# A change to a kernel

A Trainium2 kernel in Tile. Each change is traced through the code before it is run; then its result is given, and at the end why.

## The inputs

The reference program's inputs, by name, type and shape:

~~~text
x: float32 [4, 512, 512]
ctx_2048: float32 [4, 512, 512]
mask_Bx1xS2_ff0: float32 [4, 1, 512]
L0_attn_W_in: float32 [512, 1536]
L0_attn_b_in: float32 [1536]
L0_attn_W_out: float32 [512, 512]
L0_attn_b_out: float32 [512]
L0_attn_gamma: float32 [512]
L0_attn_beta: float32 [512]
L0_ffn_W_q: float32 [512, 128]
L0_ffn_keys: float32 [2, 64, 64]
L0_ffn_down_embed: float32 [1024, 512]
L0_ffn_up_embed: float32 [1024, 512]
L0_ffn_gate_w: float32 [512, 2048]
L0_ffn_up_w: float32 [512, 2048]
L0_ffn_down_w: float32 [2048, 512]
~~~

## The kernel

This version passes the check below. Lines that stand in the diff are not repeated here, as marked.

~~~python
from contextlib import ExitStack
import numpy as np
import concourse.bass as bass
import concourse.tile as tile
from concourse import mybir
from concourse.masks import make_identity
from concourse._compat import with_exitstack
F32 = mybir.dt.float32
FPR = mybir.dt.float32r
BF = mybir.dt.bfloat16
I32 = mybir.dt.int32
U32 = mybir.dt.uint32
AF = mybir.ActivationFunctionType
ALU = mybir.AluOpType
AX = mybir.AxisListType
TC = dict(schedule_with_timeline_sim=True)
B, S, D = 4, 512, 512
P = 128
NT = S // P
KC = D // P
FF = 2048
NPAIR = FF // 256
NKEY = 64
TOPK = 8
# ... lines 25 to 31 stand in the diff
def kernel_body(
    ctx: ExitStack,
    tc: tile.TileContext,
    x: bass.AP,
    ctx_in: bass.AP,
    mask: bass.AP,
    w_in: bass.AP,
    b_in: bass.AP,
    w_out: bass.AP,
    b_out: bass.AP,
    gamma: bass.AP,
    beta: bass.AP,
    w_q: bass.AP,
    keys: bass.AP,
    table: bass.AP,
    gate_w: bass.AP,
    up_w: bass.AP,
    down_w: bass.AP,
    trig: bass.AP,
    out: bass.AP,
):
    nc = tc.nc
    ve, sc, gp, pe = nc.vector, nc.scalar, nc.gpsimd, nc.tensor
    def pool(name, bufs, **kw):
        return ctx.enter_context(tc.tile_pool(name=name, bufs=bufs, **kw))
    const = pool("const", 1)
    xp = pool("xp", 1)
    wm = pool("wm", 12)
    ot = pool("ot", 11)
    raw = pool("raw", 2)
    xtp = pool("xtp", 4)
    xh = pool("xh", 4)
    vp = pool("vp", 2)
    yq = pool("yq", 2)
    qb = pool("qb", 2)
    qt = pool("qt", 2)
    yt = pool("yt", 8)
    bm = pool("bm", 1)
    sm = pool("sm", 3)
    psA = pool("psA", 4, space=bass.MemoryType.PSUM)
    psB = pool("psB", 2, space=bass.MemoryType.PSUM)
    psC = pool("psC", 2, space=bass.MemoryType.PSUM)
    cnt = [0]
    def T(pl, shape, dt=F32, tag="t"):
        cnt[0] += 1
        import sys
        fr = sys._getframe(1)
        if fr.f_code.co_name in ("acc",):
            fr = fr.f_back
        loc = fr.f_locals
        lab = fr.f_code.co_name + "".join(f"_{k}{loc[k]}" for k in ("b", "p", "t", "f", "c", "kc", "pr") if isinstance(loc.get(k), int))
        return pl.tile(shape, dt, tag=tag, name=f"{lab}_{tag}{cnt[0]}")
    def acc(pl):
        return T(pl, [P, 512])
    X = [[T(xp, [P, D], F32, f"x{b}_{t}") for t in range(NT)] for b in range(B)]
    def load_x(b):
        for t in range(NT):
            nc.sync.dma_start(X[b][t], x[b, t * P : (t + 1) * P, :])
    w_in_r = w_in.rearrange("(k p) f -> p k f", p=P)
    w_out_r = w_out.rearrange("(h k p) f -> h p k f", h=2, p=P)
    def split(dst_hi, dst_lo, src, lo_eng):
        h = sc.copy(dst_hi, src)
        lo_eng.tensor_tensor(dst_lo, src, f32(dst_hi), ALU.subtract)
        return h
    load_x(0)
    in_raw = {}
    def load_in(c):
        r = T(ot, [P, KC, 256])
        nc.sync.dma_start(r, w_in_r[:, :, c * 256 : (c + 1) * 256])
        in_raw[c] = r
    load_in(2)
    gcol = T(const, [P, KC], F32, "gcol")
    bcol = T(const, [P, KC], F32, "bcol")
    qcol = T(const, [P, 12], F32, "qcol")
    with nc.allow_non_contiguous_dma(reason="small columns"):
        nc.scalar.dma_start(gcol, gamma.rearrange("(k p) -> p k", p=P))
        nc.scalar.dma_start(bcol, beta.rearrange("(k p) -> p k", p=P))
        nc.scalar.dma_start(qcol, b_in.rearrange("(k p) -> p k", p=P))
    load_in(3)
    load_in(4)
    load_in(5)
    load_x(1)
    trg = T(ot, [P, 2, S])
    nc.sync.dma_start(trg, trig.rearrange("p (c s) -> p c s", c=2))
    load_in(0)
# ... lines 117 to 122 stand in the diff
    ident = T(const, [P, P], F32, "ident")
    make_identity(nc, ident)
    identb = T(const, [P, P], BF, "identb")
    gp.tensor_copy(identb, ident)
    mhalf = T(const, [P, 8], F32, "mhalf")
    gp.memset(mhalf, -0.5)
    ones = T(const, [P, P], F32, "ones")
    gp.memset(ones, 1.0)
    iota8 = T(const, [P, TOPK], F32, "iota8")
    for m in range(TOPK):
        gp.memset(iota8[:, m : m + 1], float(m))
    amx = T(const, [P, B * NT], F32, "amx")
    amc = T(const, [P, 2 * B], F32, "amc")
    sc_col = T(const, [P, 8], F32, "sccol")
    WI = {}
    def split_in(c, eng):
        h, l = T(wm, [P, KC, 256], FPR), T(wm, [P, KC, 256], FPR)
        split(h, l, in_raw[c], eng)
        WI[c] = (h, l)
    def w_in_chunk(c):
        h, l = WI[c // 2]
        cs = slice((c % 2) * P, (c % 2 + 1) * P)
        return [(h[:, k, cs], l[:, k, cs]) for k in range(KC)]
    oh, ol = [None] * KC, [None] * KC
    gates = {}
    def gate(inst, key):
        if key in gates:
            tc.add_manual_dep(
                getattr(inst, "ins", inst),
                gates[key],
                mybir.DependencyInfo(mybir.DependencyClass.NoSync, mybir.DependencyReason.DATA),
                reason="slots",
            )
    def mark(inst, key):
        gates[key] = getattr(inst, "ins", inst).name
    def load_wout():
        for h2 in range(2):
            r = T(raw, [P, 2, 512])
            nc.sync.dma_start(r, w_out_r[h2])
            h, l = T(ot, [P, 2, 512], FPR), T(ot, [P, 2, 512], FPR)
            gate(split(h, l, r, gp), "kv1")
            for j in range(2):
                oh[2 * h2 + j] = h[:, j, :]
                ol[2 * h2 + j] = l[:, j, :]
    def mm3(ps, triples, start=True, stop=True):
        n = len(triples)
        last = None
        for i, (lh, ll, rh, rl) in enumerate(triples):
            pe.matmul(ps, lh, rh, start=start and i == 0, stop=False)
            pe.matmul(ps, lh, rl, start=False, stop=False)
            last = pe.matmul(ps, ll, rh, start=False, stop=stop and i == n - 1)
        return last
    def stats(mv, src):
        st = T(sm, [P, 6], F32, "st")
        ve.bn_stats(st, src)
        ve.bn_aggr(mv, st)
    def rstd(rs, var, n):
# ... lines 180 to 222 stand in the diff
        xn = ln_state[b][2]
        ps = acc(psC)
        for t in range(NT):
            pe.transpose(ps[:, t * P : (t + 1) * P], xn[t][:, kc * P : (kc + 1) * P], ident)
        v = T(vp, [P, S])
        sc.activation(v, ps, AF.Identity, bias=bcol[:, kc : kc + 1], scale=gcol[:, kc : kc + 1])
        sc.copy(XTh[b][:, kc, :], v)
        ve.tensor_tensor(XTl[b][:, kc, :], v, f32(XTh[b][:, kc, :]), ALU.subtract)
    KV = {}
    def kv_chunk(b, w, c):
        ps = acc(psA)
        ch = 4 * (w + 1) + c
        wc = w_in_chunk(ch)
        last = mm3(
            ps, [(wc[k][0], wc[k][1], XTh[b][:, k, :], XTl[b][:, k, :]) for k in range(KC)]
        )
        if c % 2 == 0:
            KV[b, w, c // 2] = T(ot, [P, 2, S])
        bias = qcol[:, ch : ch + 1]
        last = sc.activation(KV[b, w, c // 2][:, c % 2, :], ps, AF.Identity, bias=bias)
        q = T(yt, [P, S])
        sc.activation(q, ps, AF.Square, bias=bias)
        if c == 0:
            KV[b, w] = q
        else:
# ... lines 248 to 254 stand in the diff
                pe.matmul(
                    pss[:, w * NT + t : w * NT + t + 1],
                    KV[b, w][:, t * P : (t + 1) * P],
                    ones[:, 0:1],
                    start=True,
                    stop=True,
                )
        ss = T(sm, [P, 8], F32, "ss")
# ... lines 263 to 268 stand in the diff
        ve.tensor_tensor(
            dg,
            ident.unsqueeze(1).broadcast_to([P, NT, P]),
            r4.unsqueeze(2).broadcast_to([P, NT, P]),
            ALU.mult,
# ... lines 274 to 296 stand in the diff
        ve.tensor_scalar(am[:, 0:2], am[:, 0:2], 0.25, 0.5, ALU.mult, ALU.add)
        ve.tensor_scalar(am[:, 2:4], am[:, 2:4], 0.5, 0.5, ALU.mult, ALU.add)
        Acol[b] = am
    YT = {}
    def q_chunk(b, c):
        ps = acc(psB)
        wc = w_in_chunk(c)
        mm3(ps, [(wc[k][0], wc[k][1], XTh[b][:, k, :], XTl[b][:, k, :]) for k in range(KC)])
        y = T(yq, [P, S])
        ve.tensor_scalar(y, ps, qcol[:, c : c + 1], Acol[b][:, c : c + 1], ALU.add, ALU.mult)
        h, l = T(yt, [P, S], FPR), T(yt, [P, S], FPR)
        sc.copy(h, y)
        i = gp.tensor_tensor(l, y, f32(h), ALU.subtract)
        YT.setdefault(b, []).append((h, l))
        return i
    OP = {}
    def out_mm(b, t, ks):
        if t not in OP:
            OP[t] = acc(psA)
        cs = slice(t * P, (t + 1) * P)
        mm3(
            OP[t],
            [(YT[b][k][0][:, cs], YT[b][k][1][:, cs], oh[k], ol[k]) for k in ks],
# ... lines 320 to 338 stand in the diff
        ve.reciprocal(m1, m1)
# ... lines 340 to 352 stand in the diff
        i = sc.activation(y, src, AF.Copy, scale=sc_col[:, col : col + 1])
        m = T(xh, [P, 512])
        sc.activation(m, y, AF.Copy, scale=float(2.0**20))
        mi = m.bitcast(I32)
        ve.tensor_scalar(mi, mi, 0x7F800000, 0x00400000, ALU.bitwise_and, ALU.bitwise_or)
        ve.scalar_tensor_tensor(y, m, 1.5 * 2.0**14, y, ALU.max, ALU.add)
# ... lines 359 to 381 stand in the diff
            nc.sync.dma_start(mk, mask[b].broadcast_to([P, D]))
            CQ[b, "m"] = mk
# ... lines 384 to 425 stand in the diff
                [
                    (h[:, k, fs], l[:, k, fs], XTh[b][:, k, :], XTl[b][:, k, :])
                    for k in range(KC)
                ],
            )
            pss.append(ps)
        s = T(vp, [P, S])
        sc.activation(s, pss[0], AF.Silu)
        hh = T(yq, [P, S])
        ve.tensor_tensor(hh, s, pss[1], ALU.mult)
        h, l = T(yt, [P, S], FPR), T(yt, [P, S], FPR)
        sc.copy(h, hh)
        ve.tensor_tensor(l, hh, f32(h), ALU.subtract)
# ... lines 439 to 445 stand in the diff
            cs = slice(t * P, (t + 1) * P)
            mm3(
                ACCS[b][t],
                [(hl[0][:, cs], hl[1][:, cs], wh[:, j, :], wl[:, j, :])],
# ... lines 450 to 480 stand in the diff
            v8 = lambda tl, c: tl[:, c : c + 64].rearrange("p (a k) -> p a k", k=8)
            v16 = lambda tl: tl[:, 0:128].rearrange("p (a t k) -> p a t k", t=2, k=8)
            R[p] = dict(
                m8=v16(fb),
                i8=v16(ub),
                s8=v8(fb, 128),
                e=v8(fb, 192),
                uf=v8(fb, 256),
                xf=v8(fb, 320),
                sel=(v8(fb, 384), v8(fb, 448)),
                pk=v8(ub, 128),
                u=v8(ub, 192),
            )
        r = R[p]
        ps = acc(psC)
        for tt in range(4):
            T8 = half * 4 + tt
            for t in range(2):
                z = Z[p + 2 * t].rearrange("p j h -> p (j h)")
                pe.matmul(
                    ps[:, (tt * 2 + t) * 64 : (tt * 2 + t + 1) * 64],
                    z[:, T8 * P : (T8 + 1) * P],
                    keyT[:, t, :],
                    start=True,
                    stop=True,
                )
        s = T(vp, [P, 4, 2, 64])
        sc.copy(s, ps.rearrange("p (a t k) -> p a t k", a=4, t=2))
        for tt in range(4):
            T8 = half * 4 + tt
            for t in range(2):
                ve.max(r["m8"][:, T8, t, :], s[:, tt, t, :])
                ve.max_index(r["i8"][:, T8, t, :], r["m8"][:, T8, t, :], s[:, tt, t, :])
    def route_topk(p, half):
        r = R[p]
        al = T(xh, [P, 4, 8, 8])
        for tt in range(4):
            T8 = half * 4 + tt
            ve.tensor_tensor(
                al[:, tt],
                r["m8"][:, T8, 0, :].unsqueeze(2).broadcast_to([P, 8, 8]),
                r["m8"][:, T8, 1, :].unsqueeze(1).broadcast_to([P, 8, 8]),
                ALU.add,
            )
            flat = al[:, tt].rearrange("p a b -> p (a b)")
            ve.max(r["s8"][:, T8, :], flat)
            ve.max_index(r["pk"][:, T8, :], r["s8"][:, T8, :], flat)
    def route_finish(p):
        r = R[p]
        s8 = r["s8"]
        ix, sel = r["e"], r["sel"]
        for t, (op, a) in enumerate(((ALU.logical_shift_right, 3), (ALU.bitwise_and, 7))):
            u, uf, xf, so = r["u"], r["uf"], r["xf"], r["sel"][t]
            ve.tensor_scalar(u, r["pk"], a, None, op)
            ve.tensor_copy(uf, u)
            ve.tensor_copy(xf, r["i8"][:, :, t, :])
            oh8 = T(xh, [P, 8, 8, 8])
            ve.tensor_tensor(
                oh8.rearrange("p a k m -> p (a k) m"),
                uf.rearrange("p a k -> p (a k)").unsqueeze(2).broadcast_to([P, 64, 8]),
                iota8.unsqueeze(1).broadcast_to([P, 64, 8]),
                ALU.is_equal,
            )
            ve.tensor_tensor(oh8, oh8, xf.unsqueeze(2).broadcast_to([P, 8, 8, 8]), ALU.mult)
            ve.tensor_reduce(so, oh8, AX.X, ALU.add)
        ve.scalar_tensor_tensor(ix, sel[0], float(NKEY), sel[1], ALU.mult, ALU.add)
        idx = T(const, [P, 8, 8], U32, f"idx_{p}")
        ve.tensor_copy(idx, ix)
        near, far = r["uf"], r["xf"]
        ve.tensor_scalar(near, ix, float(NEXP - 1), None, ALU.is_lt)
        e = r["sel"][0]
        ve.tensor_tensor(e, s8, s8[:, :, 0:1].broadcast_to([P, 8, 8]), ALU.subtract)
        sc.activation(e, e, AF.Exp)
        sm8 = T(sm, [P, 8], F32, "sm8")
        ve.tensor_reduce(sm8, e, AX.X, ALU.add)
        ve.reciprocal(sm8, sm8)
        w = T(const, [P, 8, 9], F32, f"w_{p}")
        ve.tensor_tensor(e, e, sm8.unsqueeze(2).broadcast_to([P, 8, 8]), ALU.mult)
        ve.tensor_tensor(w[:, :, 0:8], e, near, ALU.mult)
        ve.tensor_tensor(far, e, w[:, :, 0:8], ALU.subtract)
        ve.tensor_reduce(w[:, :, 8:9], far, AX.X, ALU.add)
        R[p] = (w, idx)
    EX = {}
    G = []
    LAST = {}
    def load_last():
        g = T(ot, [P, 2 * D])
        nc.sync.dma_start(g, table[NEXP - 1 : NEXP, :].broadcast_to([P, 2 * D]))
        LAST["g"] = g
    def make_gather():
        for _ in range(6):
            g = T(ot, [P, 2 * D])
            gate(gp.memset(g, 0.0), "q3")
            G.append(g)
    def expert_gather(b, t, k):
        _, idx = R[b // 2]
        i = (b % 2) * 4 + t
        n = EX.get("n", 0)
        EX["n"] = n + 1
        g = G[n % 6]
        gp.indirect_dma_start(
            out=g,
            out_offset=None,
            in_=table,
            in_offset=bass.IndirectOffsetOnAxis(ap=idx[:, i, k : k + 1], axis=0),
            bounds_check=NEXP - 2,
# ... lines 587 to 740 stand in the diff
    "mask_Bx1xS2_ff0",
    "L0_attn_W_in",
    "L0_attn_b_in",
    "L0_attn_W_out",
    "L0_attn_b_out",
    "L0_attn_gamma",
    "L0_attn_beta",
    "L0_ffn_W_q",
    "L0_ffn_keys",
    "table",
    "L0_ffn_gate_w",
    "L0_ffn_up_w",
    "L0_ffn_down_w",
    "trig",
]
_OUTS = [((4, 512, 512), "float32")]
def _layout(inputs):
    a = {k: np.asarray(v) for k, v in inputs.items()}
    rot = D // 2
    perm = np.concatenate([np.arange(0, rot, 2), np.arange(1, rot, 2), np.arange(rot, D)])
    cols = np.concatenate([perm, D + perm, 2 * D + perm])
    a["L0_attn_W_in"] = a["L0_attn_W_in"][:, cols]
    a["L0_attn_b_in"] = a["L0_attn_b_in"][cols]
    a["L0_attn_W_out"] = a["L0_attn_W_out"][perm, :]
    a["table"] = np.concatenate([a.pop("L0_ffn_down_embed"), a.pop("L0_ffn_up_embed")], axis=1)
    inv = np.float32(1) / np.power(10000.0, np.arange(0, rot, 2) / rot).astype(np.float32)
    ang = (np.arange(S, dtype=np.float32)[:, None] * inv[None, :]).astype(np.float64)
    a["trig"] = np.concatenate([np.cos(2 * ang).T, np.sin(2 * ang).T], axis=1).astype(np.float32)
    return a
def kernel(**inputs):
    import concourse.bacc as _bacc
    import concourse.tile as _tile
    from concourse.bass_utils import run_bass_kernel_spmd as _run
    data = _layout(inputs)
    nc = _bacc.Bacc("TRN2", target_bir_lowering=False, num_devices=1)
    arrays, args = {}, []
    for name in _INS:
        a = np.ascontiguousarray(data[name])
        arrays[f"in_{name}_dram"] = a
        args.append(
            nc.dram_tensor(
                f"in_{name}_dram", a.shape, mybir.dt.from_np(a.dtype), kind="ExternalInput"
            ).ap()
        )
    for i, (shape, dtype) in enumerate(_OUTS):
        args.append(
            nc.dram_tensor(
                f"out_{i}_dram", shape, mybir.dt.from_np(np.dtype(dtype)), kind="ExternalOutput"
            ).ap()
        )
    with _tile.TileContext(nc, **TC) as tc:
        kernel_body(tc, *args)
    r = _run(nc, [arrays], core_ids=[0])
    return r.results[0]["out_0_dram"]
~~~

## The check

Each version is built for the chip and then run in the instruction-level simulator with its race detector on. The run must end, and the outputs must be finite and agree with the reference within bounds. A version can fail by a data race, a semaphore race, a deadlock, NaN or inf, wrong values, a read of memory that it has not written, or a refusal by the build. The simulator fills memory that was never written with NaN and refuses most reads of bytes that still belong to an earlier tile. Tile gives a tile its slot at its first write; tiles of one tag take their slots in the order in which the code first writes them, while other ready work may be reordered; a deadlock over slots is found when the kernel is built.

## Change 1, to the kernel above

~~~diff
--- before.py
+++ after.py
@@ -25,7 +25,7 @@
 NEXP = 1024
 LN_EPS = 1e-5
 FP8_MAX = 448.0
-HP = 150
+HP = 0
 def f32(ap):
     return ap.bitcast(F32)
 @with_exitstack
@@ -117,6 +117,8 @@
     load_in(1)
     bo = T(bm, [P, D])
     nc.sync.dma_start(bo, b_out.rearrange("(o f) -> o f", o=1).broadcast_to([P, D]))
+    wq = T(const, [P, KC, P], F32, "wq")
+    nc.sync.dma_start(wq, w_q.rearrange("(k p) f -> p k f", p=P))
     keyT = T(const, [P, 2, NKEY], F32, "keyT")
     for h in range(2):
         nc.sync.dma_start(keyT[h * 64 : (h + 1) * 64], keys.rearrange("t d k -> d t k"))
@@ -180,43 +182,38 @@
         v = T(sm, [P, n], F32, f"vpe{n}")
         ve.tensor_scalar(v, var, LN_EPS, None, ALU.add)
         gp.tensor_tensor(rs, v, mhalf[:, 0:n], ALU.pow)
-    def layernorm(dst, src):
+    LN = {}
+    def ln_a(key, src):
         mv = T(sm, [P, 2], F32, "mv")
         stats(mv, src)
         rs = T(sm, [P, 1], F32, "rs")
         rstd(rs, mv[:, 1:2], 1)
+        LN[key] = (mv, rs)
+    def ln_b(key, dst, src):
+        mv, rs = LN.pop(key)
         ve.tensor_scalar(dst, src, mv[:, 0:1], rs, ALU.subtract, ALU.mult)
-    def transpose_split(tiles, dst_hi, dst_lo, col):
-        for i, src in enumerate(tiles):
-            ps = acc(psC)
-            for kc in range(KC):
-                pe.transpose(ps[:, kc * P : (kc + 1) * P], src[:, kc * P : (kc + 1) * P], ident)
-            c0 = (col + i) * P
-            psv = ps.rearrange("p (k c) -> p k c", k=KC)
-            sc.copy(dst_hi[:, :, c0 : c0 + P], psv)
-            ve.tensor_tensor(
-                dst_lo[:, :, c0 : c0 + P], psv, f32(dst_hi[:, :, c0 : c0 + P]), ALU.subtract
-            )
     XTh, XTl = [None] * B, [None] * B
     ln_state = {}
-    def ln1_tile(b, t):
-        if t == 0:
+    def ln1_a(b, ts):
+        if b not in ln_state:
             ln_state[b] = (
                 T(sm, [P, NT, 2], F32, "mv4"),
                 T(sm, [P, NT], F32, "rs4"),
                 [T(xh, [P, D]) for _ in range(NT)],
             )
         mv, rs, xn = ln_state[b]
-        stats(mv[:, t, :], X[b][t])
-        if t % 2 == 1:
-            rstd(rs[:, t - 1 : t + 1], mv[:, t - 1 : t + 1, 1], 2)
-            for u in (t - 1, t):
-                ve.tensor_scalar(
-                    xn[u], X[b][u], mv[:, u, 0:1], rs[:, u : u + 1], ALU.subtract, ALU.mult
-                )
-    def ln1_bias(b):
-        for t in range(NT):
-            gp.tensor_tensor(X[b][t], X[b][t], bo, ALU.add)
+        for t in ts:
+            stats(mv[:, t, :], X[b][t])
+        t0, n = ts[0], len(ts)
+        rstd(rs[:, t0 : t0 + n], mv[:, t0 : t0 + n, 1], n)
+    def ln1_b(b, ts):
+        mv, rs, xn = ln_state[b]
+        for t in ts:
+            ve.tensor_scalar(
+                xn[t], X[b][t], mv[:, t, 0:1], rs[:, t : t + 1], ALU.subtract, ALU.mult
+            )
+    def ln1_bias(b, t):
+        gp.tensor_tensor(X[b][t], X[b][t], bo, ALU.add)
     def ln1_transpose(b, kc):
         if kc == 0:
             XTh[b], XTl[b] = T(xtp, [P, KC, S], FPR), T(xtp, [P, KC, S], FPR)
@@ -248,7 +245,8 @@
             gp.tensor_tensor(KV[b, w], KV[b, w], q, ALU.add)
         return last
     Acol = {}
-    def a_chain(b):
+    CH = {}
+    def chain_a(b):
         pss = acc(psC)
         for w in range(2):
             for t in range(NT):
@@ -263,6 +261,9 @@
         ve.tensor_copy(ss, pss[:, 0:8])
         rr = T(sm, [P, 8], F32, "rr")
         gp.tensor_tensor(rr, ss, mhalf, ALU.pow)
+        CH[b] = rr
+    def chain_b(b):
+        rr = CH[b]
         r4 = T(sm, [P, NT], F32, "r4")
         ve.tensor_tensor(r4, rr[:, 0:NT], rr[:, NT : 2 * NT], ALU.mult)
         dg = T(yq, [P, NT, P])
@@ -274,23 +275,31 @@
         )
         psr = acc(psC)
         pe.matmul(psr, ones, dg.rearrange("p t c -> p (t c)"), start=True, stop=True)
-        rb = psr.unsqueeze(1).broadcast_to([P, 2, S])
+        CH[b] = psr
+    def chain_c(b):
+        rb = CH[b].unsqueeze(1).broadcast_to([P, 2, S])
         K0, K2, V0, V2 = KV[b, 0, 0], KV[b, 0, 1], KV[b, 1, 0], KV[b, 1, 1]
-        am = T(sm, [P, 8], F32, "am")
         ve.tensor_tensor(K0, K0, rb, ALU.mult)
         xc = T(ot, [P, 2, S])
         gp.tensor_tensor(xc[:, 0, :], K0[:, 0, :], V0[:, 1, :], ALU.mult)
         gp.tensor_tensor(xc[:, 1, :], K0[:, 1, :], V0[:, 0, :], ALU.mult)
         gp.tensor_tensor(xc[:, 0, :], xc[:, 0, :], xc[:, 1, :], ALU.add)
         ve.tensor_tensor(K2, K2, rb, ALU.mult)
-        def ttr(o, i0, i1, a):
-            ve.tensor_tensor_reduce(o, i0, i1, 1.0, 0.0, ALU.mult, ALU.add, am[:, a : a + 1])
+        CH[b] = (xc, T(sm, [P, 8], F32, "am"))
+    def ttr(b, o, i0, i1, a):
+        am = CH[b][1]
+        ve.tensor_tensor_reduce(o, i0, i1, 1.0, 0.0, ALU.mult, ALU.add, am[:, a : a + 1])
+    def chain_d(b):
+        K0, K2, V2 = KV[b, 0, 0], KV[b, 0, 1], KV[b, 1, 1]
         for j in range(2):
-            ttr(V2[:, j, :], K2[:, j, :], V2[:, j, :], 2 + j)
-        ttr(V0, K0, V0, 4)
+            ttr(b, V2[:, j, :], K2[:, j, :], V2[:, j, :], 2 + j)
+    def chain_e(b):
+        xc, am = CH[b]
+        K0, V0 = KV[b, 0, 0], KV[b, 1, 0]
+        ttr(b, V0, K0, V0, 4)
         ve.tensor_tensor(V0[:, 0, :], V0[:, 0, :], V0[:, 1, :], ALU.subtract)
-        ttr(V0[:, 0, :], V0[:, 0, :], trg[:, 0, :], 5)
-        ttr(xc[:, 0, :], xc[:, 0, :], trg[:, 1, :], 6)
+        ttr(b, V0[:, 0, :], V0[:, 0, :], trg[:, 0, :], 5)
+        ttr(b, xc[:, 0, :], xc[:, 0, :], trg[:, 1, :], 6)
         ve.tensor_tensor(am[:, 5:6], am[:, 5:6], am[:, 6:7], ALU.subtract)
         ve.tensor_tensor(am[:, 0:1], am[:, 4:5], am[:, 5:6], ALU.add)
         ve.tensor_tensor(am[:, 1:2], am[:, 4:5], am[:, 5:6], ALU.subtract)
@@ -320,19 +329,26 @@
             start=ks[0] == 0,
             stop=ks[-1] == KC - 1,
         )
-    def out_fin(b, t):
+    def out_a(b, t):
         ps = OP.pop(t)
         xt = X[b][t]
         ve.scalar_tensor_tensor(xt, xt, 2.0, ps, ALU.mult, ALU.add)
-        layernorm(xt, xt)
+        ln_a((b, t), xt)
+    def out_b(b, t):
+        xt = X[b][t]
+        ln_b((b, t), xt, xt)
         ve.tensor_reduce(
             amx[:, b * NT + t : b * NT + t + 1], xt, AX.X, ALU.max, apply_absolute_value=True
         )
-    def global_max(col_dst, src, bias):
+    GM = {}
+    def gmax_a(src):
         m = T(sm, [P, 1], F32, "gm")
         ve.tensor_reduce(m, src, AX.X, ALU.max)
         ps = acc(psC)
         pe.transpose(ps[0:1, 0:P], m, ident)
+        GM["p"] = ps
+    def gmax_b():
+        ps = GM["p"]
         m1 = T(sm, [1, 1], F32, "gm1")
         ve.tensor_reduce(m1, ps[0:1, 0:P], AX.X, ALU.max)
         ve.tensor_scalar(m1, m1, 1e-12, None, ALU.max)
@@ -340,13 +356,11 @@
         ve.tensor_scalar(m1, m1, FP8_MAX, None, ALU.mult)
         ps2 = acc(psC)
         pe.matmul(ps2[:, 0:1], ones[0:1, :], m1, start=True, stop=True)
-        ve.tensor_copy(sc_col[:, col_dst : col_dst + 1], ps2[:, 0:1])
+        GM["q"] = ps2
+    def gmax_c(c):
+        ve.tensor_copy(sc_col[:, c : c + 1], GM["q"][:, 0:1])
         ve.tensor_scalar(
-            sc_col[:, col_dst + 1 : col_dst + 2],
-            sc_col[:, col_dst : col_dst + 1],
-            float(2.0**20),
-            None,
-            ALU.mult,
+            sc_col[:, c + 1 : c + 2], sc_col[:, c : c + 1], float(2.0**20), None, ALU.mult
         )
     def quantize(dst, src, col):
         y = T(yq, [P, 512])
@@ -359,23 +373,22 @@
         ve.scalar_tensor_tensor(dst, m, 1.5 * 2.0**14, y, ALU.max, ALU.subtract, reverse1=True)
         return i
     ctx_r = ctx_in.rearrange("b (k p) f -> b p k f", p=P)
-    def ctx_amax(b):
-        for h in range(2):
-            r = T(raw, [P, 2, 512])
-            nc.sync.dma_start(r, ctx_r[b, :, 2 * h : 2 * h + 2, :])
-            ve.tensor_reduce(
-                amc[:, 2 * b + h : 2 * b + h + 1], r, AX.XY, ALU.max, apply_absolute_value=True
-            )
+    def ctx_amax(b, h):
+        r = T(raw, [P, 2, 512])
+        nc.sync.dma_start(r, ctx_r[b, :, 2 * h : 2 * h + 2, :])
+        ve.tensor_reduce(
+            amc[:, 2 * b + h : 2 * b + h + 1], r, AX.XY, ALU.max, apply_absolute_value=True
+        )
     CQ = {}
-    def ctx_quant(b):
-        cq = T(ot, [P, KC, 512], BF)
-        for h in range(2):
-            r = T(raw, [P, 2, 512])
-            nc.sync.dma_start(r, ctx_r[b, :, 2 * h : 2 * h + 2, :])
-            for j in range(2):
-                gate(quantize(cq[:, 2 * h + j, :], r[:, j, :], 2), "kv3")
-        CQ[b] = cq
-    def cross_tile(b, t, first):
+    def ctx_quant(b, k):
+        if k == 0:
+            CQ[b] = T(ot, [P, KC, 512], BF)
+        if k % 2 == 0:
+            CQ["r"] = T(raw, [P, 2, 512])
+            nc.sync.dma_start(CQ["r"], ctx_r[b, :, k : k + 2, :])
+        gate(quantize(CQ[b][:, k, :], CQ["r"][:, k % 2, :], 2), "kv3")
+    CT = {}
+    def c_quant(b, t):
         xt = X[b][t]
         if t == 0:
             mk = T(bm, [P, D])
@@ -384,42 +397,70 @@
         q = T(qb, [P, D], BF)
         quantize(q, xt, 0)
         gp.tensor_tensor(xt, xt, CQ[b, "m"], ALU.add)
+        CT[b, t] = q
+    def c_mm(b, t, pool=None):
+        xt = X[b][t]
+        q = CT.pop((b, t))
         pst = T(psC, [P, KC, P], BF)
         for k in range(KC):
             pe.transpose(pst[:, k, :], q[:, k * P : (k + 1) * P], identb)
         qT = T(qt, [P, KC, P], BF)
         sc.copy(qT, pst)
-        ps = acc(psB if first else psC)
+        ps = acc(pool or psC)
         for k in range(KC):
             pe.matmul(ps, qT[:, k, :], CQ[b][:, k, :], start=k == 0, stop=k == KC - 1)
         ve.scalar_tensor_tensor(xt, ps, sc_col[:, 4:5], xt, ALU.mult, ALU.add)
-        layernorm(xt, xt)
-    def x2t_tile(b, t):
+        ln_a((b, t), xt)
+    def c_norm(b, t):
+        ln_b((b, t), X[b][t], X[b][t])
+    def x2_transpose(b, t, build, q, pool=None):
+        src = X[b][t]
+        ps = acc(pool or psC)
+        for kc in range(KC):
+            pe.transpose(ps[:, kc * P : (kc + 1) * P], src[:, kc * P : (kc + 1) * P], ident)
+        psv = ps.rearrange("p (k c) -> p k c", k=KC)
+        if build:
+            if t == 0:
+                XTh[b], XTl[b] = T(xtp, [P, KC, S], FPR), T(xtp, [P, KC, S], FPR)
+            cs = slice(t * P, (t + 1) * P)
+            hi = XTh[b][:, :, cs]
+            sc.copy(hi, psv)
+            ve.tensor_tensor(XTl[b][:, :, cs], psv, f32(hi), ALU.subtract)
+        if q:
+            xf = T(vp, [P, KC, P])
+            sc.copy(xf, psv)
+            query(b, t, xf)
+    Z = {}
+    def query(b, t, xf):
+        ps = acc(psC)
+        for k in range(KC):
+            pe.matmul(ps[:, 0:P], wq[:, k, :], xf[:, k, :], start=k == 0, stop=k == KC - 1)
         if t == 0:
-            XTh[b], XTl[b] = T(xtp, [P, KC, S], FPR), T(xtp, [P, KC, S], FPR)
-        transpose_split([X[b][t]], XTh[b], XTl[b], t)
+            Z[b] = T(ot, [P, S, 2])
+            gp.memset(Z[b], 0.0)
+        for h in range(2):
+            hs = slice(h * 64, (h + 1) * 64)
+            sc.copy(Z[b][hs, t * P : (t + 1) * P, h], ps[hs, 0:P])
     gate_r = gate_w.rearrange("(k p) f -> p k f", p=P)
     up_r = up_w.rearrange("(k p) f -> p k f", p=P)
     down_r = down_w.rearrange("(f p) d -> p f d", p=P)
     WP = {}
-    def load_pair(key, pr):
-        tiles = []
+    def load_w(key, pr, w):
         fs = slice(pr * 256, (pr + 1) * 256)
-        for src in (gate_r[:, :, fs], up_r[:, :, fs], down_r[:, 2 * pr : 2 * pr + 2, :]):
-            shp = [P] + [int(s) for s in src.shape[1:]]
-            r = T(raw, shp)
-            nc.sync.dma_start(r, src)
-            h, l = T(wm, shp, FPR), T(wm, shp, FPR)
-            gate(split(h, l, r, gp), "kv3")
-            tiles.append((h, l))
-        WP[key, pr] = tiles
+        src = (gate_r[:, :, fs], up_r[:, :, fs], down_r[:, 2 * pr : 2 * pr + 2, :])[w]
+        shp = [P] + [int(v) for v in src.shape[1:]]
+        r = T(raw, shp)
+        nc.sync.dma_start(r, src)
+        h, l = T(wm, shp, FPR), T(wm, shp, FPR)
+        gate(split(h, l, r, gp), "kv3")
+        WP[key, pr, w] = (h, l)
     ACCS = {}
     def mlp_gu(b, f):
         pr, j = f // 2, f % 2
         fs = slice(j * P, (j + 1) * P)
         pss = []
         for w in range(2):
-            h, l = WP[b, pr][w]
+            h, l = WP[b, pr, w]
             ps = acc(psB)
             mm3(
                 ps,
@@ -439,7 +480,7 @@
         return h, l
     def mlp_down(b, f, hl):
         pr, j = f // 2, f % 2
-        wh, wl = WP[b, pr][2]
+        wh, wl = WP[b, pr, 2]
         if f == 0:
             ACCS[b] = [acc(psA) for _ in range(NT)]
         for t in range(NT):
@@ -450,31 +491,15 @@
                 start=f == 0,
                 stop=f == 2 * NPAIR - 1,
             )
-    def final_tile(b, t):
+    def final_a(b, t):
         xt = X[b][t]
         ve.tensor_tensor(xt, xt, ACCS[b][t], ALU.add)
+        ln_a((b, t), xt)
+    def final_b(b, t):
         o = T(xh, [P, D])
-        layernorm(o, xt)
+        ln_b((b, t), o, X[b][t])
         nc.sync.dma_start(out[b, t * P : (t + 1) * P, :], o)
-    WQ = {}
-    Z = {}
     R = {}
-    def load_wq():
-        r = T(raw, [P, KC, P])
-        nc.sync.dma_start(r, w_q.rearrange("(k p) f -> p k f", p=P))
-        h, l = T(yt, [P, KC, P], FPR), T(yt, [P, KC, P], FPR)
-        split(h, l, r, gp)
-        WQ["w"] = (h, l)
-    def query(b):
-        h, l = WQ["w"]
-        ps = acc(psC)
-        mm3(ps, [(h[:, k, :], l[:, k, :], XTh[b][:, k, :], XTl[b][:, k, :]) for k in range(KC)])
-        z = T(ot, [P, S, 2])
-        gp.memset(z, 0.0)
-        for h in range(2):
-            hs = slice(h * 64, (h + 1) * 64)
-            sc.copy(z[hs, :, h], ps[hs, :])
-        Z[b] = z
     def route_scores(p, half):
         if half == 0:
             fb, ub = T(xh, [P, 512]), T(xh, [P, 512], U32)
@@ -587,154 +612,210 @@
             oob_is_err=False,
         )
         EX[b, t, k] = g
-    def expert_group(b, t, gi):
+    def expert_dots(b, t, gi):
         w = R[b // 2][0]
         i = (b % 2) * 4 + t
         EX[b, t, 8] = LAST["g"]
         dots = T(sm, [P, 3], F32, "dots")
-        xt = X[b][t]
-        ks = range(3 * gi, 3 * gi + 3)
-        for j, k in enumerate(ks):
+        for j in range(3):
+            k = 3 * gi + j
             g = EX[b, t, k]
-            junk = EX["junk"] if k == 8 else g[:, 0:D]
+            junk = T(vp, [P, D]) if k == 8 else g[:, 0:D]
             ve.tensor_tensor_reduce(
-                junk, xt, g[:, 0:D], 1.0, 0.0, ALU.mult, ALU.add, dots[:, j : j + 1]
+                junk, X[b][t], g[:, 0:D], 1.0, 0.0, ALU.mult, ALU.add, dots[:, j : j + 1]
             )
         ew = T(sm, [P, 3], F32, "ew")
         sc.activation(ew, dots, AF.Silu)
-        ve.tensor_tensor(ew, ew, w[:, i, 3 * gi : 3 * gi + 3], ALU.mult)
+        gp.tensor_tensor(ew, ew, w[:, i, 3 * gi : 3 * gi + 3], ALU.mult)
+        EX[b, t, "w"] = ew
+    def expert_axpy(b, t, gi):
+        ew = EX[b, t, "w"]
+        xt = X[b][t]
         if gi == 0:
             EX["acc"] = T(xh, [P, D])
         a = EX["acc"]
-        for j, k in enumerate(ks):
-            src = xt if k == 0 else a
-            dst = xt if k == 8 else a
+        for j in range(3):
+            k = 3 * gi + j
             ve.scalar_tensor_tensor(
-                dst, EX[b, t, k][:, D:], ew[:, j : j + 1], src, ALU.mult, ALU.add
-            )
-    def expert_junk(b, t):
-        EX["junk"] = T(vp, [P, D])
+                xt if k == 8 else a,
+                EX[b, t, k][:, D:],
+                ew[:, j : j + 1],
+                xt if k == 0 else a,
+                ALU.mult,
+                ALU.add,
+            )
     split_in(2, ve)
-    for t in range(NT):
-        ln1_tile(0, t)
+    ln1_a(0, [0, 1])
+    ln1_a(0, [2, 3])
+    ln1_b(0, [0, 1, 2, 3])
     for kc in range(KC):
         ln1_transpose(0, kc)
     split_in(3, ve)
     split_in(4, gp)
     split_in(5, gp)
     gp.tensor_scalar(bo, bo, 0.5, None, ALU.mult)
+    def do(side, i):
+        for fn, *args in side.get(i, []):
+            fn(*args)
     def kv(b, side):
         for i in range(8):
             last = kv_chunk(b, i // 4, i % 4)
-            if i < len(side):
-                side[i]()
+            do(side, i)
         mark(last, f"kv{b}")
-        a_chain(b)
-    def qout(b, side):
-        ln1_bias(b)
+    def qout(b, side, oside):
         for c in range(NT):
             i = q_chunk(b, c)
+            do(side, c)
         mark(i, f"q{b}")
         for t in range(NT):
             out_mm(b, t, range(0, KC - 1))
-            if t < len(side):
-                side[t]()
+            do(oside, t)
         for t in range(NT):
             out_mm(b, t, range(KC - 1, KC))
-            out_fin(b, t)
-    ln = lambda b: [lambda t=t: ln1_tile(b, t) for t in range(NT)]
-    xt_ = lambda b: [lambda k=k: ln1_transpose(b, k) for k in range(KC)]
-    kv(0, ln(1) + xt_(1))
+            out_a(b, t)
+            if t > 0:
+                out_b(b, t - 1)
+            do(oside, NT + t)
+        out_b(b, NT - 1)
+    def merge(*ds):
+        r = {}
+        for d in ds:
+            for k, v in d.items():
+                r.setdefault(k, []).extend(v)
+        return r
+    def ln_side(b, i0):
+        return {
+            i0: [(ln1_a, b, [0, 1])],
+            i0 + 1: [(ln1_a, b, [2, 3])],
+            i0 + 2: [(ln1_b, b, [0, 1])],
+            i0 + 3: [(ln1_b, b, [2, 3])],
+        }
+    def xt_side(b, i0):
+        return {i0 + k: [(ln1_transpose, b, k)] for k in range(KC)}
+    def bias_side(b, i0):
+        return {i0 + t: [(ln1_bias, b, t)] for t in range(NT)}
+    chain = lambda b: {
+        0: [(chain_a, b)],
+        1: [(chain_b, b)],
+        2: [(chain_c, b)],
+        3: [(chain_d, b)],
+        4: [(chain_e, b)],
+    }
+    chain_q = lambda b: {k: v for k, v in chain(b).items() if k < 4}
+    chain_o = lambda b: {0: [(chain_e, b)]}
+    cq = lambda b, i0: {i0 + k: [(ctx_quant, b, k)] for k in range(KC)}
+    kv(0, merge(ln_side(1, 0), xt_side(1, 4)))
     split_in(0, ve)
     split_in(1, ve)
     load_x(2)
     load_x(3)
-    kv(1, ln(2))
+    kv(1, merge(chain(0), ln_side(2, 4), bias_side(0, 4)))
     load_wout()
-    for b in range(B):
-        ctx_amax(b)
     load_last()
-    global_max(2, amc, 0)
-    qout(0, xt_(2))
-    kv(2, ln(3))
-    qout(1, xt_(3))
-    kv(3, [])
-    qout(2, [])
-    ctx_quant(0)
-    qout(3, [])
+    qout(0, chain_q(1), merge(chain_o(1), xt_side(2, 0)))
+    kv(2, merge(ln_side(3, 0), bias_side(1, 4), {i: [(ctx_amax, i // 2, i % 2)] for i in range(8)}))
+    qout(1, chain_q(2), merge(chain_o(2), xt_side(3, 0)))
+    kv(3, merge(bias_side(2, 0), bias_side(3, 4), {2: [(gmax_a, amc)], 3: [(gmax_b,)], 4: [(gmax_c, 2)]}))
+    qout(2, chain_q(3), merge(chain_o(3), cq(0, 0)))
+    qout(3, {0: [(load_w, 0, 0, 0)], 1: [(load_w, 0, 0, 1)], 2: [(load_w, 0, 0, 2)]}, {})
     make_gather()
-    ctx_quant(2)
-    load_pair(0, 0)
-    global_max(0, amx, 0)
+    gmax_a(amx)
+    gmax_b()
+    gmax_c(0)
     cc = sc_col[:, 4:5]
     ve.tensor_tensor(cc, sc_col[:, 0:1], sc_col[:, 2:3], ALU.mult)
     ve.reciprocal(cc, cc)
-    for t in range(NT):
-        cross_tile(0, t, True)
-        x2t_tile(0, t)
+    for i in range(NT + 2):
+        if i < NT:
+            c_quant(0, i)
+        if 0 < i <= NT:
+            c_mm(0, i - 1, psA)
+        if i > 1:
+            c_norm(0, i - 2)
+            x2_transpose(0, i - 2, True, False, psB)
     def experts(b):
+        grp = [(t, gi) for t in range(NT) for gi in range(3)]
+        def gat(i):
+            if i < len(grp):
+                t, gi = grp[i]
+                for k in range(3 * gi, min(8, 3 * gi + 3)):
+                    expert_gather(b, t, k)
+        todo = [(0.0, lambda: (gat(0), gat(1)))]
+        for i, (t, gi) in enumerate(grp):
+            todo.append((2.2, lambda t=t, gi=gi: expert_dots(b, t, gi)))
+            todo.append((1.9, lambda i=i, t=t, gi=gi: (expert_axpy(b, t, gi), gat(i + 2))))
+        return todo
+    def cross(b, build):
         todo = []
-        def gat(t, gi):
-            for k in range(3 * gi, min(8, 3 * gi + 3)):
-                expert_gather(b, t, k)
-        grp = [(t, gi) for t in range(NT) for gi in range(3)]
-        for i, (t, gi) in enumerate(grp):
-            def step(i=i, t=t, gi=gi):
-                if i == 0:
-                    gat(*grp[0])
-                if i + 1 < len(grp):
-                    gat(*grp[i + 1])
-                if gi == 2:
-                    expert_junk(b, t)
-                expert_group(b, t, gi)
-            todo.append(step)
+        for i in range(NT + 3):
+            if i < NT:
+                todo.append((1.55, lambda i=i: (ctx_quant(b, i))))
+            if 0 < i <= NT:
+                todo.append((1.55, lambda i=i: c_quant(b, i - 1)))
+            if 1 < i <= NT + 1:
+                todo.append((1.4, lambda i=i: c_mm(b, i - 2)))
+            if i > 2:
+                todo.append(
+                    (1.0, lambda i=i: (c_norm(b, i - 3), x2_transpose(b, i - 3, build, True)))
+                )
         return todo
-    def cross(b):
-        return [lambda t=t: cross_tile(b, t, False) for t in range(NT)]
-    def x2t(b):
-        return [lambda t=t: x2t_tile(b, t) for t in range(NT)]
     def routing(p):
         return [
-            lambda: query(p),
-            lambda: query(p + 2),
-            lambda: route_scores(p, 0),
-            lambda: route_scores(p, 1),
-            lambda: route_topk(p, 0),
-            lambda: route_topk(p, 1),
-            lambda: route_finish(p),
+            (1.5, lambda: route_scores(p, 0)),
+            (1.5, lambda: route_scores(p, 1)),
+            (1.5, lambda: route_topk(p, 0)),
+            (1.5, lambda: route_topk(p, 1)),
+            (5.0, lambda: route_finish(p)),
         ]
-    inter = lambda a, b: [y for x in zip(a, b) for y in x]
+    xt2 = lambda b: [(0.65, lambda t=t: x2_transpose(b, t, True, False)) for t in range(NT)]
+    q0 = [(0.0, lambda t=t: x2_transpose(0, t, False, True)) for t in range(NT)]
+    order = [0, 2, 1, 3]
     background = {
-        0: [load_wq] + inter(cross(2), x2t(2)) + routing(0)
-        + [lambda: ctx_quant(1)] + inter(cross(1), x2t(1)) + experts(0),
-        1: [lambda: ctx_quant(3)] + inter(cross(3), x2t(3)) + [load_wq] + routing(1) + experts(1),
-        3: x2t(2) + experts(3),
-        2: experts(2),
+        0: q0 + cross(2, True) + routing(0) + experts(0) + cross(1, False),
+        2: xt2(1) + cross(3, False) + routing(1) + experts(2),
+        1: xt2(3) + experts(1),
+        3: experts(3),
     }
-    order = [0, 1, 3, 2]
-    steps = [(b, pr) for b in order for pr in range(NPAIR)]
-    for b in order:
+    steps = [(b, pr, w) for b in order for pr in range(NPAIR) for w in range(3)]
+    loaded = 3
+    for bi, b in enumerate(order):
         todo = background[b]
-        n = len(todo)
-        done = 0
+        if bi > 0:
+            pb = order[bi - 1]
+            fin = []
+            for t in range(NT):
+                fin.append((1.4, lambda t=t: final_a(pb, t)))
+                if t > 0:
+                    fin.append((0.4, lambda t=t: final_b(pb, t - 1)))
+            fin.append((0.4, lambda: final_b(pb, NT - 1)))
+            todo = fin + todo
+        total = sum(c for c, _ in todo)
+        spent = 0.0
+        pos = 0
         prev = None
-        for f in range(2 * NPAIR):
-            if f % 2 == 0:
-                i = steps.index((b, f // 2)) + 1
-                if i < len(steps):
-                    load_pair(*steps[i])
+        nf = 2 * NPAIR
+        for f in range(nf):
+            n = loaded + (1 if f % 2 == 0 else 2)
+            while loaded < min(n, len(steps)):
+                load_w(*steps[loaded])
+                loaded += 1
             with tc.high_priority(offset=HP):
                 hl = mlp_gu(b, f)
             if prev is not None:
                 mlp_down(b, f - 1, prev)
             prev = hl
-            want = n * (f + 1) // (2 * NPAIR - 1)
-            while done < min(n, want):
-                todo[done]()
-                done += 1
-        mlp_down(b, 2 * NPAIR - 1, prev)
-        for t in range(NT):
-            final_tile(b, t)
+            want = total * (f + 1) / (nf - 1)
+            while pos < len(todo) and spent + todo[pos][0] * 0.5 <= want:
+                spent += todo[pos][0]
+                todo[pos][1]()
+                pos += 1
+        assert pos == len(todo)
+        mlp_down(b, nf - 1, prev)
+    for t in range(NT):
+        final_a(order[-1], t)
+        if t > 0:
+            final_b(order[-1], t - 1)
+    final_b(order[-1], NT - 1)
 _INS = [
     "x",
     "ctx_2048",
~~~

### Trace

1. Hunks in order.
- `HP` goes from 150 to 0.
- `wq` [P,KC,P] F32 is added to `const` under its own tag and filled by DMA.
- `layernorm` and `ln1_tile` are split into a/b halves (tags `mv`, `rs`, `mv4`, `rs4`; pool `xh`), and `transpose_split` goes.
- `a_chain` becomes `chain_a` to `chain_e` (psC, `yq`, `ot`, `am`).
- `out_fin`, `global_max`, `ctx_amax`, `ctx_quant` and `cross_tile` are split (`raw`, `ot`, `qb`, `qt`, psA/psC).
- `query` works per tile with plain `wq`, `xf` in `vp`, and `Z` in `ot`.
- `load_pair` becomes `load_w` (`raw`, `wm`).
- The final and expert steps are split, and the `ew` product goes to gpsimd.
- The driver uses batch order 0, 2, 1, 3 and cost-weighted background lists. No `bufs` number changes.

2. `ot` (11 slots) in the attention phase. In `kv(1)` the live tiles are trg 1, KV0 4, KV1 up to 4 and xc 1, which is 10. After `load_wout` and `load_last`: trg 1, KV1 4, weights 4, last 1, and xc from `chain_c(1)`, exactly 11. Does `kv(2)` find slots? `chain_o(1)` issues `chain_e(1)` in `qout(0)`, which ends KV1 and xc. In `qout(2)` the merged list puts `chain_e(3)` before `ctx_quant(0, 0)`, so CQ[0] finds one. Closed.

3. `ot` later. Last 1, CQ[0] 1 and weights 4 leave five slots for six memsets. The sixth waits for batch 3's output matmuls, whose gpsimd inputs come before the `q3` mark. In the MLP phase last 1, G 6, Z[0], CQ[2] and Z[2] make 10. Z[0] and Z[2] end at `route_scores(0, 1)`, before `cross(1, False)`. Closed.

4. `xh`, `xtp`, `yt`. `ln1_b(2)` runs at i = 6, 7 of `kv(1)`, after batch 1's transposes in `kv(0)`. XT[2] is written in the output half of `qout(0)`, after q chunks have read XT[0]. XT[1] is rebuilt in background[2] after every `mlp_gu(0, f)`, and XT[3] in background[1] after batch 2. `yt` holds two squares plus h and l at c = 0 of `qout`, then eight h/l tiles once `chain_a` has read the squares. Closed.

5. `wm` (12). Steps 0 to 2 take six tiles in `qout(3)`, where the eight tiles of chunks 2 to 5 are already done. f=0 loads step 3 (8 tiles live), f=1 steps 4 and 5 (12 live). f=2 loads step 6 and needs pair 0's gate tiles, last read by `mlp_gu(0, 1)`. f=3 loads steps 7 and 8; pair 0's down tiles were read by `mlp_down(b, 1)`, emitted at f=2. Closed.

6. Can PSUM accumulators deadlock at a batch change? For b=3 the total is 7.2 + 49.2 = 56.4, so want at f=0 is 3.76. Final_a 0, final_a 1 and final_b 0 go out, while final_a 2 needs 3.9. `mlp_down(3, 0)` is then emitted before `final_a(1, 2)` and needs its psA slot. That final runs on VectorE and gpsimd, reads batch 1's finished sums and needs nothing from the blocked matmul; `mv` has three slots and at most two are in use. Other ready work may be reordered, so no cycle shows. This is the tightest ordering place.

7. Do the background lists empty? At f=15 want is total × 16/15, above the largest value of spent plus half a cost, so `assert pos == len(todo)` holds. The `pb` lambdas run within the same loop turn, so late binding is harmless.

8. Routing data. `R[0]` reads Z[0] and Z[2], `R[1]` Z[1] and Z[3]. Query(0) comes first in background[0], query(2) before `routing(0)`, query(1) at its end, and query(3) before `routing(1)`. Experts 0 and 1 use R[0], experts 2 and 3 R[1], always later. `X[1]` is transposed before `experts(1)` alters it, and `X[3]` before `experts(3)`. `Z` is memset whole before its half writes. Closed.

9. Gather ring of six. Groups 0 and 1 fill 0 to 5. Group 2 takes 0, 1 after axpy 0; group 3 takes 2, 3, 4 after axpy 1; group 4 takes 5, 0, 1 after axpy 2. Each has been read first. The dot product overwrites only `g[:, 0:D]`, and axpy reads `g[:, D:]`. Closed.

10. Other operands. `bo` is halved before any `ln1_bias`, and every bias precedes its `out_a`. The gpsimd `ew` product reads SBUF only, as the Trainium skill's PSUM page requires. `wq` and `xf` are both fp32, and the 128 output columns fit one bank. `qb` holds two quantized tiles at most. psC frees `psr` at `chain_c`. Whether `high_priority` takes an offset of 0 is not shown.

11. Does the new `const` tile fit? Bytes per partition for the large pools: xp 16 × 2048 = 32768; wm 12 × 4096 = 49152; ot 11 × 4096 = 45056; raw 8192; xtp 4 × 8192 = 32768; xh 8192; vp 4096; yq 4096; qb 2048; qt 2048; yt 16384; bm 2048. The sum is 206848.

12. `const`, each tile rounded up to 32 bytes: gcol 32, bcol 32, qcol 64, wq 2048, keyT 512, ident 512, identb 256, mhalf 32, ones 512, iota8 32, amx 64, amc 32, sccol 32, two idx 512, two w 576. The sum is 5248, of which 2048 is new.

13. `sm` has tags st, vpe1, vpe2, mv, rs, mv4, rs4, ss, rr, r4, am, gm, gm1, sm8, dots, ew: 16 × 3 × 32 = 1536. The total is 206848 + 5248 + 1536 = 213632.

14. The Trainium skill's SBUF page gives 224 KiB active less 16 KiB of descriptor scratch, about 208 KiB or 212992 bytes. The new total is 640 over. The version before is 211584, which fits by 1408, agreeing with its pass. The old `load_wq` used rotating `raw` and `yt` slots, so its removal gives nothing back. Unpadded, const is 5200 and sm 816, for 212864, under by 128. The result thus depends on the 32-byte padding and on the exact reserve.

15. Weighing. Slot order, ring reuse and data flow close; the riskiest order is `mlp_down(3, 0)` ahead of `final_a(1, 2)`, and it has no cycle. The one fault found is space: 2048 permanent bytes added where 1408 were free with padded slots. The likeliest outcome is that the build refuses the kernel for lack of SBUF, with a pass the main alternative if the reserve is slightly smaller than stated.

Verdict before the run: the build refuses it (chance of passing: 42 in 100).

### Result

The version was refused by the build.

~~~text
ValueError: Not enough space for pool "sm" with 1.5 kb per partition, max_allocated=0 in MemoryType.SB. There was 0.71875 kb per partition left
  Pool allocated at kernel.py:56
  line 873, in kernel: kernel_body(tc, *args)
~~~

## Trying a fix

Steps 11 to 15 found this fault. The refused pool "sm" wants 1.5 kb, the 1536 bytes of step 13, and 0.71875 kb, or 736 bytes, is left. The shortfall is 800 bytes, not 640; step 12's 2048-byte `wq` causes it and needs a rotating slot.

~~~diff
--- before.py
+++ after.py
@@ -118,6 +118,4 @@
     bo = T(bm, [P, D])
     nc.sync.dma_start(bo, b_out.rearrange("(o f) -> o f", o=1).broadcast_to([P, D]))
-    wq = T(const, [P, KC, P], F32, "wq")
-    nc.sync.dma_start(wq, w_q.rearrange("(k p) f -> p k f", p=P))
     keyT = T(const, [P, 2, NKEY], F32, "keyT")
     for h in range(2):
@@ -719,4 +717,6 @@
     qout(2, chain_q(3), merge(chain_o(3), cq(0, 0)))
     qout(3, {0: [(load_w, 0, 0, 0)], 1: [(load_w, 0, 0, 1)], 2: [(load_w, 0, 0, 2)]}, {})
+    wq = T(yt, [P, KC, P])
+    nc.sync.dma_start(wq, w_q.rearrange("(k p) f -> p k f", p=P))
     make_gather()
     gmax_a(amx)
~~~

Dropping the `const` tile leaves 736 + 2048 = 2784 bytes for the 1536 of `sm`. After `qout(3)` the eight `yt` tiles of batch 3 end without needing `wq`. The MLP then keeps at most four h/l tiles live, so `wq` makes five of eight. The risk is a second fault that the space error hid, such as a slot deadlock, an offset of 0, or an order around `mlp_down(3, 0)`. Chance of passing: 73 in 100.

The patched version read memory that it had not written, or went out of bounds.

~~~text
RuntimeError: Attempt to read data for sbuf tensor ctx_quant_b2_t512_2264 (id: 403) accessed memory that's potentially conflicting with
  - load_wout_t158_697 (line 83, id: 137)
~~~

### A second try, on top of the first

The space fault is gone: the build passes, and a fault that it hid now shows. The simulator refuses a read of a tile made in `ctx_quant` with b=2, whose bytes still belong to a `load_wout` tile. That is likely `CQ[2]`, in an `ot` slot of an output weight. In `cross`, turn i=2 emits `ctx_quant(b, 2)`, `c_quant(b, 1)` and `c_mm(b, 0)`. That `c_mm` reads `CQ[b][:, k, :]` for all four k, but `ctx_quant(b, 3)` comes only at i=3. Batches 1 and 3 share the slip; batch 0 is quantized whole in `qout(2)`. The change's staggering set it off. All four quantizations must precede the first `c_mm`. Delaying only `c_mm` would make the third tile wait for one of the two `qb` slots until `c_mm` has read the first; to avoid that wait, everything after `ctx_quant` moves one turn later.

~~~diff
--- before.py
+++ after.py
@@ -748,14 +748,14 @@
     def cross(b, build):
         todo = []
-        for i in range(NT + 3):
+        for i in range(NT + 4):
             if i < NT:
                 todo.append((1.55, lambda i=i: (ctx_quant(b, i))))
-            if 0 < i <= NT:
-                todo.append((1.55, lambda i=i: c_quant(b, i - 1)))
             if 1 < i <= NT + 1:
-                todo.append((1.4, lambda i=i: c_mm(b, i - 2)))
-            if i > 2:
+                todo.append((1.55, lambda i=i: c_quant(b, i - 2)))
+            if 2 < i <= NT + 2:
+                todo.append((1.4, lambda i=i: c_mm(b, i - 3)))
+            if i > 3:
                 todo.append(
-                    (1.0, lambda i=i: (c_norm(b, i - 3), x2_transpose(b, i - 3, build, True)))
+                    (1.0, lambda i=i: (c_norm(b, i - 4), x2_transpose(b, i - 4, build, True)))
                 )
         return todo
~~~

At i=3 `ctx_quant(b, 3)` now precedes `c_mm(b, 0)`, so every k is written for batches 1, 2 and 3. Each stage still runs four times and the costs sum to the same, so the lists empty. `qb` still holds two tiles, and `ot` peaks at the same ten. Tile counts stay as they were, so no space is added. What remains is a later fault in the expert or final steps that the stopped run never reached. Chance of passing: 85 in 100.

The patched version passed the check.

The run, in the simulator and not on a chip, confirms both patches together. It does not test batches 1 and 3 apart, nor the second patch without the first. The two patches cure both faults. They give up the early `wq` load and one turn of overlap in `cross`; quantizing two slices per turn at i=0 and i=1 was another place. "needs a rotating slot" is too strong: any 800 bytes freed would do.

## Why change 1 failed

At build time each pool must fit in what remains of a partition; the allocator's refusal states that rule. Before the change the query weights borrowed rotating slots of `raw` and `yt`, whose sizes their removal does not shrink.

The second rule is that every slice which a matmul reads must be written by an instruction earlier in the code. Before the change, one `ctx_quant(b)` call wrote the whole tile ahead of `cross_tile`.

On a chip. The build refuses this version, so no program exists and nothing reaches a chip.

The trace in hindsight. The forecast of a refusal was right, by the right cause; steps 11 to 13 decided it.

Step 14, "The new total is 640 over": the message gives 1536 − 736 = 800. "which fits by 1408": the spare was 1248, and step 15 repeats 1408. The listed tiles re-add correctly, so 160 bytes lie in the reserve or in lines left out; no run shows which.

Step 14, "depends on the 32-byte padding": the message prices `sm` at 1.5 KiB, so padding applies. By the printed tiles alone, even unpadded, 736 + 48 saved in `const` = 784 bytes would not hold 816.

Step 15, "Slot order, ring reuse and data flow close": data flow did not. No step compared the turns of `ctx_quant` and `c_mm` inside `cross`, and the first patched run stopped there. The patched version passes with the order of step 6, `mlp_down(3, 0)` before `final_a(1, 2)`, and with the offset of 0 in step 10, so the check accepts both.

To carry over. When a change moves weights from rotating slots into a permanent `bufs=1` tile, add the full tile to the padded per-partition total and credit nothing for the removed use unless a pool's `bufs` or largest tile shrinks or one of its tags goes. If the sum lands within a few hundred bytes of the limit, allow for small costs that the printed lines do not show. When it also splits a whole-tile step into staggered slices, write out the turns and check that the last slice is written before the first reader of the whole tile.
